# Output hand-off of the second-to-last batch in the final pipeline step, across the scalar, vector and GpSimd queues

A Trainium2 kernel in raw Bass, reviewed for correctness before it was run.

## The reference

~~~python
import numpy as np
import jax
import jax.numpy as jnp
def _softmax(x, axis=-1):
    return jax.nn.softmax(x, axis=axis)
def _gelu(x):
    return jax.nn.gelu(x, approximate=True)
def _silu(x):
    return jax.nn.silu(x)
def _sigmoid(x):
    return jax.nn.sigmoid(x)
def _layernorm(x, axis=-1, eps=1e-05):
    m = jnp.mean(x, axis=axis, keepdims=True)
    v = jnp.var(x, axis=axis, keepdims=True)
    return (x - m) / jnp.sqrt(v + eps)
def _scatter_add(tgt, idx, src, axis=0):
    return tgt.at[idx].add(src)
def _segment_sum(src, seg, n):
    return jax.ops.segment_sum(src, seg, n)
kernel_name = 'mk_xattn_seq_d1_seqx_r4_860e7f'
def setup_inputs(seed: int=0):
    np.random.seed(seed)
    _w = jnp.asarray
    def _rec_inputs():
        import jax
        import jax.numpy as jnp
        _rk = jax.random.key(seed)
        x = -0.000296 + 1 * jax.random.normal(jax.random.fold_in(_rk, 1), (8, 256, 320), jnp.float32)
        _lenS = 256 - jax.random.randint(jax.random.fold_in(_rk, 7), (8,), 0, max(1, 256 // 4) + 1, jnp.int32)
        _lenS2 = 120 - jax.random.randint(jax.random.fold_in(_rk, 8), (8,), 0, max(1, 120 // 4) + 1, jnp.int32)
        _ctx_2048P = jax.random.normal(jax.random.fold_in(_rk, 11), (8, 16, 512), jnp.float32)
        _ctx_2048c = jax.random.dirichlet(jax.random.fold_in(_rk, 511), 0.3 * jnp.ones((16,), jnp.float32), (8, 120))
        _ctx_2048t = jnp.einsum('bsk,bkd->bsd', _ctx_2048c, _ctx_2048P)
        _ctx_2048t = _ctx_2048t * jax.lax.rsqrt(jnp.mean(jnp.square(_ctx_2048t)) + 1e-12) * 0.953939
        ctx_2048 = 0.00118529 + 0.99962 * (_ctx_2048t + 0.3 * jax.random.normal(jax.random.fold_in(_rk, 611), (8, 120, 512), jnp.float32))
        fside_Bx4x4_0 = jax.random.uniform(jax.random.fold_in(_rk, 12), (8, 4, 4), jnp.float32, 0.0, 0.981965)
        return (x, ctx_2048, fside_Bx4x4_0)
    x, ctx_2048, fside_Bx4x4_0 = _rec_inputs()
    def _L0_xattn_setup():
        import jax, jax.numpy as jnp
        import numpy as np
        HEADS = 20
        NUM_IP_TOKENS = 4
        NUM_DUMMY_TOKENS = 4
        IP_SCALE = 1.0
        ASPECT_RATIO = 1.0
        NEG = -10000.0
        def _grid_hw(seq_len, aspect_ratio):
            width = int((seq_len / aspect_ratio) ** 0.5)
            height = seq_len // width
            while width * height != seq_len:
                if width * height < seq_len:
                    width += 1
                else:
                    width -= 1
                height = seq_len // width
            return (height, width)
        def _sdpa(q, k, v, mask=None):
            dh = q.shape[-1]
            scores = jnp.einsum('bhqd,bhkd->bhqk', q, k) / jnp.sqrt(jnp.asarray(dh, q.dtype))
            if mask is not None:
                scores = scores + mask
            probs = jax.nn.softmax(scores, axis=-1)
            return jnp.einsum('bhqk,bhkd->bhqd', probs, v)
        def _split_heads(x, heads):
            b, l, d = x.shape
            return x.reshape(b, l, heads, d // heads).transpose(0, 2, 1, 3)
        def _merge_heads(x):
            b, h, l, dh = x.shape
            return x.transpose(0, 2, 1, 3).reshape(b, l, h * dh)
        def _ip_mask(bbox, batch_size, seq_len, dtype):
            M = bbox.shape[1]
            height, width = _grid_hw(seq_len, ASPECT_RATIO)
            x = jnp.linspace(0.0, 1.0, width, dtype=dtype)
            y = jnp.linspace(0.0, 1.0, height, dtype=dtype)
            yg, xg = jnp.meshgrid(y, x, indexing='ij')
            xg = xg.reshape(-1)
            yg = yg.reshape(-1)
            x1, y1, x2, y2 = (bbox[..., 0:1], bbox[..., 1:2], bbox[..., 2:3], bbox[..., 3:4])
            inside = (xg >= x1) & (xg <= x2) & (yg >= y1) & (yg <= y2)
            ip_mask = jnp.where(inside, 0.0, NEG).astype(dtype)
            ip_mask = jnp.transpose(ip_mask, (0, 2, 1))[:, None]
            ip_mask = jnp.repeat(ip_mask, NUM_IP_TOKENS // M, axis=-1)
            dummy = jnp.where(jnp.any(inside, axis=1), NEG, 0.0).astype(dtype)
            dummy = jnp.repeat(dummy[:, None, :, None], NUM_DUMMY_TOKENS, axis=-1)
            return jnp.concatenate([dummy, ip_mask], axis=-1)
        key = jax.random.key(seed)
        ks = jax.random.split(key, 12)
        B, S, D, C = (4, 1024, 320, 512)
        text_len, M = (77, 4)
        hidden_states = jax.random.normal(ks[0], (B, S, D), jnp.float32)
        encoder_hidden_states = jax.random.normal(ks[1], (B, text_len + NUM_IP_TOKENS + NUM_DUMMY_TOKENS, C), jnp.float32)
        p1 = jax.random.uniform(ks[2], (B, M, 2), jnp.float32)
        p2 = jax.random.uniform(ks[3], (B, M, 2), jnp.float32)
        bbox = jnp.concatenate([jnp.minimum(p1, p2), jnp.maximum(p1, p2)], axis=-1)
        s = 0.02
        w_q = jax.random.normal(ks[4], (D, D), jnp.float32) * s
        w_k = jax.random.normal(ks[5], (C, D), jnp.float32) * s
        w_v = jax.random.normal(ks[6], (C, D), jnp.float32) * s
        w_k_ip = jax.random.normal(ks[7], (C, D), jnp.float32) * s
        w_v_ip = jax.random.normal(ks[8], (C, D), jnp.float32) * s
        w_out = jax.random.normal(ks[9], (D, D), jnp.float32) * s
        b_out = jnp.zeros((D,), jnp.float32)
        return {'hidden_states': hidden_states, 'encoder_hidden_states': encoder_hidden_states, 'bbox': bbox, 'w_q': w_q, 'w_k': w_k, 'w_v': w_v, 'w_k_ip': w_k_ip, 'w_v_ip': w_v_ip, 'w_out': w_out, 'b_out': b_out}
    _L0_xattn_all = _L0_xattn_setup()
    _L0_xattn_in = {k: v for k, v in _L0_xattn_all.items() if k in ('w_q', 'w_k', 'w_v', 'w_k_ip', 'w_v_ip', 'w_out', 'b_out')}
    del _L0_xattn_all
    return {'x': x, 'ctx_2048': ctx_2048, 'fside_Bx4x4_0': fside_Bx4x4_0, 'L0_xattn_w_q': _L0_xattn_in['w_q'], 'L0_xattn_w_k': _L0_xattn_in['w_k'], 'L0_xattn_w_v': _L0_xattn_in['w_v'], 'L0_xattn_w_k_ip': _L0_xattn_in['w_k_ip'], 'L0_xattn_w_v_ip': _L0_xattn_in['w_v_ip'], 'L0_xattn_w_out': _L0_xattn_in['w_out'], 'L0_xattn_b_out': _L0_xattn_in['b_out']}
def reference(x, ctx_2048, fside_Bx4x4_0, L0_xattn_w_q, L0_xattn_w_k, L0_xattn_w_v, L0_xattn_w_k_ip, L0_xattn_w_v_ip, L0_xattn_w_out, L0_xattn_b_out):
    import jax
    import jax.numpy as jnp
    def _L0_xattn_ref(hidden_states, encoder_hidden_states, bbox, w_q, w_k, w_v, w_k_ip, w_v_ip, w_out, b_out):
        import jax, jax.numpy as jnp
        import numpy as np
        HEADS = 20
        NUM_IP_TOKENS = 4
        NUM_DUMMY_TOKENS = 4
        IP_SCALE = 1.0
        ASPECT_RATIO = 1.0
        NEG = -10000.0
        def _grid_hw(seq_len, aspect_ratio):
            width = int((seq_len / aspect_ratio) ** 0.5)
            height = seq_len // width
            while width * height != seq_len:
                if width * height < seq_len:
                    width += 1
                else:
                    width -= 1
                height = seq_len // width
            return (height, width)
        def _sdpa(q, k, v, mask=None):
            dh = q.shape[-1]
            scores = jnp.einsum('bhqd,bhkd->bhqk', q, k) / jnp.sqrt(jnp.asarray(dh, q.dtype))
            if mask is not None:
                scores = scores + mask
            probs = jax.nn.softmax(scores, axis=-1)
            return jnp.einsum('bhqk,bhkd->bhqd', probs, v)
        def _split_heads(x, heads):
            b, l, d = x.shape
            return x.reshape(b, l, heads, d // heads).transpose(0, 2, 1, 3)
        def _merge_heads(x):
            b, h, l, dh = x.shape
            return x.transpose(0, 2, 1, 3).reshape(b, l, h * dh)
        def _ip_mask(bbox, batch_size, seq_len, dtype):
            M = bbox.shape[1]
            height, width = _grid_hw(seq_len, ASPECT_RATIO)
            x = jnp.linspace(0.0, 1.0, width, dtype=dtype)
            y = jnp.linspace(0.0, 1.0, height, dtype=dtype)
            yg, xg = jnp.meshgrid(y, x, indexing='ij')
            xg = xg.reshape(-1)
            yg = yg.reshape(-1)
            x1, y1, x2, y2 = (bbox[..., 0:1], bbox[..., 1:2], bbox[..., 2:3], bbox[..., 3:4])
            inside = (xg >= x1) & (xg <= x2) & (yg >= y1) & (yg <= y2)
            ip_mask = jnp.where(inside, 0.0, NEG).astype(dtype)
            ip_mask = jnp.transpose(ip_mask, (0, 2, 1))[:, None]
            ip_mask = jnp.repeat(ip_mask, NUM_IP_TOKENS // M, axis=-1)
            dummy = jnp.where(jnp.any(inside, axis=1), NEG, 0.0).astype(dtype)
            dummy = jnp.repeat(dummy[:, None, :, None], NUM_DUMMY_TOKENS, axis=-1)
            return jnp.concatenate([dummy, ip_mask], axis=-1)
        B, S, D = hidden_states.shape
        residual = hidden_states
        end_pos = encoder_hidden_states.shape[1] - (NUM_IP_TOKENS + NUM_DUMMY_TOKENS)
        text = encoder_hidden_states[:, :end_pos]
        ip_h = encoder_hidden_states[:, end_pos:]
        q = _split_heads(hidden_states @ w_q, HEADS)
        k = _split_heads(text @ w_k, HEADS)
        v = _split_heads(text @ w_v, HEADS)
        out_text = _sdpa(q, k, v)
        out_text = _merge_heads(out_text)
        mask_ip = _ip_mask(bbox, B, S, hidden_states.dtype)
        k_ip = _split_heads(ip_h @ w_k_ip, HEADS)
        v_ip = _split_heads(ip_h @ w_v_ip, HEADS)
        out_ip = _merge_heads(_sdpa(q, k_ip, v_ip, mask=mask_ip))
        out = out_text + IP_SCALE * out_ip
        out = out @ w_out + b_out
        out = out + residual
        return out
    x = _L0_xattn_ref(x, ctx_2048, fside_Bx4x4_0, L0_xattn_w_q, L0_xattn_w_k, L0_xattn_w_v, L0_xattn_w_k_ip, L0_xattn_w_v_ip, L0_xattn_w_out, L0_xattn_b_out)
    return x
_drawn_inputs = setup_inputs
def setup_inputs(seed=0):
    import zlib
    import numpy as np
    out = dict(_drawn_inputs(seed))
    spreads = {'L0_xattn_b_out': (0.0, 0.1)}
    factors = {'L0_xattn_w_q': 5.564, 'L0_xattn_w_k': 8.0, 'L0_xattn_w_k_ip': 6.296}
    for name, (base, spread) in spreads.items():
        noise = np.random.default_rng([zlib.crc32(name.encode()), seed]).standard_normal(out[name].shape)
        drawn = base * np.exp(spread * noise) if base else spread * noise
        out[name] = jnp.asarray(drawn.astype(out[name].dtype))
    for name, factor in factors.items():
        out[name] = (out[name] * factor).astype(out[name].dtype)
    return out
~~~

## The kernel before

This version passed the check below.

Parts that the change does not touch are left out, as marked.

~~~python
from contextlib import ExitStack
import concourse.bass as bass
from concourse import mybir
F32 = mybir.dt.float32
F32R = mybir.dt.float32r
ALU = mybir.AluOpType
ACT = mybir.ActivationFunctionType
X = mybir.AxisListType.X
P = 128
B, S, D, C = 8, 256, 320, 512
H, DH = 20, 16
TEXT, IP = 112, 8
KEYS = TEXT + IP
BOX = IP // 2
GRID = 16
PAIRS = H // 2
QT = S // P
CC = C // P
XC = 3
DP = XC * P
GROUP = 4
GROUPS = H // GROUP
HPC = P // DH
SCALE = float(DH) ** -0.5
NEG = -10000.0 / SCALE
STACK = 3 * 32
SHIFT = 4
IDENT = 0
XG = IDENT + P
YG = XG + 1
NEG_SECOND = YG + QT
NEG_LOWER = NEG_SECOND + 1
SHIFT_ROWS = NEG_LOWER + 1
SUM_COLS = SHIFT_ROWS + 2
BLOCK = SUM_COLS + 3 * 32
CONSTS = BLOCK + DP
# ... lines 37 to 58 left out
def build(nc, xT, x, ctxT, ctx_ipT, bbox, wq, wk, wv, wk_ip, wv_ip, w_out, b_out, consts, out):
    ctx = ExitStack()
    with ctx:
        def sb(name, shape, dt=F32):
            return ctx.enter_context(nc.sbuf_tensor(name, shape, dt))
        def sem(name):
            return ctx.enter_context(nc.semaphore(name))
        k_dram = nc.dram_tensor("k_dram", (2, PAIRS, 2, DH, B, KEYS), F32, kind="Internal").ap()
        vip_dram = nc.dram_tensor("vip_dram", (IP, B, DP), F32, kind="Internal").ap()
        q_dram = nc.dram_tensor("q_dram", (2, 2, DP // 32, 32, S), F32, kind="Internal").ap()
        shift_dram = nc.dram_tensor("shift_dram", (2, 2, PAIRS, S), F32, kind="Internal").ap()
# ... lines 70 to 127 left out
        bank = [ctx.enter_context(nc.psum_tensor(f"bank{i}", [P, 512], F32)) for i in range(8)]
# ... lines 129 to 155 left out
        log_done, seed_done, zr_done, rz_done = (sem(n) for n in ("log_done", "seed_done", "zr_done", "rz_done"))
        ot_done, on_done, onh_done, onl_done = (sem(n) for n in ("ot_done", "on_done", "onh_done", "onl_done"))
        out_ready, xb_done, y_done, y_stored = (sem(n) for n in ("out_ready", "xb_done", "y_done", "y_stored"))
        splits = []
# ... lines 160 to 164 left out
        K_SPLIT = len(splits)
        splits.append((wq_in, 16, wq_h[:], wq_l[:], w_raw[:, 0, 0:XC, :]))
        Q_SPLIT = len(splits)
        splits.append((wv_in, 16, wv_h[:], wv_l[:], w_raw[:, 1, :, 0:D]))
        V_SPLIT = len(splits)
        splits.append((vip_w_in, 16, wkip_h[:], wkip_l[:], ctx_raw[:, :, 0:DP]))
        VIP_SPLIT = len(splits)
# ... lines 172 to 524 left out
                image_out(b, 1)
                both(8)
                both(9)
                pe.wait_ge(oi_done, 2 * b + 1)
                transpose_max(c)
                if exists(b - 1):
                    pe.wait_ge(oi_done, 2 * b + 2)
                    project_out(b - 1, 0)
                    pe.wait_ge(sl_done, c + 1)
                    project_out(b - 1, 1)
                for chunk in (1, 2):
                    text_out(b, k, chunk)
                    text_sums(b, k, chunk)
            def last_step(b, k):
                score_b(b, k, 4)
                score_b(b, k, 5)
                text_out(b, k, 0)
                image_out(b, 0)
                image_out(b, 1)
                score_b(b, k, 6)
                score_b(b, k, 7)
                text_sums(b, k, 0)
                pe.wait_ge(oi_done, 2 * b + 2)
                project_out(b - 1, 0)
                score_b(b, k, 8)
                project_out(b - 1, 1)
                score_b(b, k, 9)
                text_sums(b, k, 1)
                text_sums(b, k, 2)
                text_out(b, k, 1)
                text_out(b, k, 2)
            pe.wait_ge(high, Q_SPLIT)
            pe.wait_ge(low, Q_SPLIT)
            pe.wait_ge(kl_done, 1)
            project_q(0)
            pe.wait_ge(high, V_SPLIT)
            pe.wait_ge(low, V_SPLIT)
            pe.wait_ge(kl_done, 7)
            for b in range(3):
                project_v(b)
            pe.wait_ge(ql_done, 2)
            image_values()
            project_v(3)
            pe.wait_ge(vipn_done, 1)
            project_q(1)
            for n in range(2 * GROUPS):
                score_a(0, 0, n)
                if n % 2 and n < 8:
                    project_v(4 + n // 2)
            pe.wait_ge(ql_done, 4)
            pe.wait_ge(va_done, B)
            pe.wait_ge(con_in, 16)
            transpose_max(0)
            pe.wait_ge(low, len(splits))
            pe.wait_ge(ones_set, 4)
            every_step(pe, step)
            pe.wait_ge(oi_done, 2 * B)
            for j in range(XC):
                for t in range(QT):
                    project_out(B - 1, t, [j])
        @block.scalar
        def _(act):
            copy = nc.scalar.copy
            nc.scalar.preload_act_table_set("natural_log_exp_and_others")
            def split(n):
                loaded, count, hi, _, raw = splits[n]
                act.wait_ge(loaded, count)
                copy(hi, raw).then_inc(high, 1)
            def split_x(c):
                act.wait_ge(x_in, 16 * (c + 1))
                copy(x_h[:], x_raw[:]).then_inc(xh_done, 1)
            for n in range(K_SPLIT):
                split(n)
            split_x(0)
            split(Q_SPLIT - 1)
            split(V_SPLIT - 1)
            act.wait_ge(k_ready, 1)
            for m in range(XC):
                mm = copy(kc_h[m][:, :, TEXT:KEYS],
                          spare[0][:, 64 * m:64 * m + 64].rearrange("p (n b) -> p b n", b=B))
            mm.then_inc(kh_done, 1)
            for m in range(XC):
                for half in range(2):
                    act.wait_ge(k_ready, 2 * m + half + 2)
                    copy(kc_h[m][:, 4 * half:4 * half + 4, 0:TEXT],
                         bank[2 * m + half][:, 0:448].rearrange("p (b n) -> p b n", b=4)).then_inc(kh_done, 1)
            split(VIP_SPLIT - 1)
            split(VIP_SPLIT)
            def high_q(c, part):
                act.wait_ge(q_ready, 2 * c + part + 1)
                if part == 0 and not (isinstance(c, int) and c == 0):
                    act.wait_ge(q_stored, 32 * c)
                if part == 0:
                    copy(q_h[:, 0:2, :], spare[0][:].rearrange("p (m n) -> p m n", m=2)).then_inc(qh_done, 1)
                else:
                    copy(q_h[:, 2, :], spare[1][:, 0:S]).then_inc(qh_done, 1)
            def values(c, k):
                if not (isinstance(c, int) and c < 2):
                    act.wait_ge(oz_ready, XC * (c - 1))
                src = v_all[:, c]
                copy(v[k][:, 0:16:2, 0:DH], src[:, 0:16:2, :])
                copy(v[k][:, 1:16:2, DH:32], src[:, 1:16:2, :])
                copy(v[k][:, 16:H, 0:DH], src[:, 16:H, :])
                copy(v[k][:, 16:H, DH:32], src[:, 16:H, :]).then_inc(v_done, 1)
            def high_shift(c):
                act.wait_ge(shift_ready, c + 1)
                if not (isinstance(c, int) and c == 0):
                    act.wait_ge(shift_stored, 16 * c)
                copy(shift[:, 0], spare[1][0:H, 0:S]).then_inc(sh_done, 1)
            def image_exp(c):
                act.wait_ge(ipd_done, c + 1)
                if not (isinstance(c, int) and c == 0):
                    act.wait_ge(ipp_done, c)
                nc.scalar.activation(ipe[:], ipd[:], ACT.Exp, scale=SCALE).then_inc(ipe_done, 1)
            def probabilities(b, p):
                act.wait_ge(b_ready, PAIRS * b + p + 1)
                if p in (0, 4, 8) and not (isinstance(b, int) and b == 0):
                    act.wait_ge(oz_ready, XC * (b - 1) + p // 4 + 1)
                nc.scalar.activation(probs[:, p, :], b_banks(b)[p % len(b_banks(b))][0:TEXT, :], ACT.Exp,
                                     scale=SCALE).then_inc(p_done, 1)
            def high_ip(b, k, part):
                act.wait_ge(ipt_ready, 2 * b + part + 1)
                if part == 0:
                    if not (isinstance(b, int) and b == 0):
                        act.wait_ge(oip_ready, 2 * b)
                    copy(pip[0:64, 2, :], ip_bank(b, k, 0)[0:64, 0:S]).then_inc(pih_done, 1)
                else:
                    copy(pip[0:64, 0:2, :],
                         ip_bank(b, k, 1)[0:64, :].rearrange("p (m n) -> p m n", m=2)).then_inc(pih_done, 1)
            def image_part(b, part):
                act.wait_ge(oip_ready, 2 * b + part + 1)
                if part == 0:
                    if not (isinstance(b, int) and b == 0):
                        act.wait_ge(on_done, XC * b)
                    copy(oi[:, 0:2, :], spare[1][:].rearrange("p (m n) -> p m n", m=2)).then_inc(oi_done, 1)
                else:
                    copy(oi[:, 2, :], spare[0][:, 0:S]).then_inc(oi_done, 1)
            def high_out(b, c):
                act.wait_ge(on_done, XC * b + c + 1)
                if c == 0 and not (isinstance(b, int) and b == 0):
                    act.wait_ge(out_ready, QT * b)
                copy(on_h[:, c, :], on[:, c, :]).then_inc(onh_done, 1)
            def seed(b, k, c):
                turn = (k + c) % 2
                if sums_apart(b, c):
                    act.wait_ge(z_ready, c)
                else:
                    act.wait_ge(oz_ready, XC * b + c + 1)
                if isinstance(b, int) and b == 0 and c == 0:
                    act.wait_ge(k_stored, 16 * 4 * XC)
                if c == 2 or not (isinstance(b, int) and b == 0):
                    act.wait_ge(ot_done, XC * b + c - 1)
                nc.scalar.activation(log_z[:, turn, :], sums(b, k, c), ACT.Ln).then_inc(log_done, 1)
                act.wait_ge(log_done, XC * b + c + 1)
                nc.scalar.activation(rz[:, turn, :], log_z[:, turn, :], ACT.Exp, scale=-1.0).then_inc(seed_done, 1)
            def step(b, k):
                c = b + 1
                if exists(b + 2):
                    high_q(b + 2, 0)
                    if exists(b - 1):
                        high_out(b - 1, 1)
                    high_q(b + 2, 1)
                if exists(b - 1):
                    probabilities(b, 0)
                    probabilities(b, 1)
                if not exists(c):
                    last_step(b, k)
                    return
                high_ip(b, k, 0)
                high_ip(b, k, 1)
                if not exists(b - 1):
                    probabilities(b, 0)
                    probabilities(b, 1)
                if not exists(b + 2):
                    high_out(b - 1, 1)
                probabilities(b, 2)
                probabilities(b, 3)
                if exists(b - 1):
                    high_out(b - 1, 2)
                if exists(b + 3):
                    act.wait_ge(q_ready, 2 * (b + 3))
                    split_x(b + 3)
                probabilities(b, 4)
                values(c, 1 - k)
                probabilities(b, 5)
                seed(b, k, 0)
                probabilities(b, 6)
                image_part(b, 0)
                probabilities(b, 7)
                image_part(b, 1)
                probabilities(b, 8)
                probabilities(b, 9)
                high_shift(c)
                image_exp(c)
                seed(b, k, 1)
                high_out(b, 0)
                seed(b, k, 2)
            def last_step(b, k):
                probabilities(b, 2)
                probabilities(b, 3)
                high_ip(b, k, 0)
                high_ip(b, k, 1)
                high_out(b - 1, 1)
                probabilities(b, 4)
                probabilities(b, 5)
                probabilities(b, 6)
                high_out(b - 1, 2)
                image_part(b, 0)
                image_part(b, 1)
                probabilities(b, 7)
                probabilities(b, 8)
                probabilities(b, 9)
                for chunk in range(XC):
                    seed(b, k, chunk)
                for chunk in range(XC):
                    high_out(b, chunk)
            def copy_v(b):
                act.wait_ge(va_ready, b + 1)
                copy(v_all[:, b], v_bank[b % 4][0:TEXT, 0:D].rearrange("p (h d) -> p h d", h=H)).then_inc(va_done, 1)
            high_q(0, 0)
            high_q(0, 1)
            act.wait_ge(q_ready, 2)
            split_x(1)
            act.wait_ge(high, len(splits))
            act.wait_ge(low, len(splits))
            for b in range(3):
                copy_v(b)
            act.wait_ge(vipn_ready, 1)
            copy(vipn[:], spare[1][0:B * IP, 0:DP]).then_inc(vipn_done, 1)
            copy_v(3)
            high_q(1, 0)
            high_q(1, 1)
            for b in range(4, B):
                copy_v(b)
            act.wait_ge(q_ready, 4)
            split_x(2)
            act.wait_ge(va_done, B)
            act.wait_ge(zeroed, 4)
            values(0, 0)
            high_shift(0)
            image_exp(0)
            every_step(act, step)
        @block.vector
        def _(dve):
            sub = lambda o, a, b: nc.vector.tensor_tensor(o, a, b, ALU.subtract)
            def split_x(c):
                dve.wait_ge(xh_done, c + 1)
                nc.vector.scalar_tensor_tensor(x_l[:, 2, :], x_h[:, 2, :], con[:, NEG_LOWER:NEG_LOWER + 1],
                                               x_raw[:, 2, :], ALU.mult, ALU.add).then_inc(xl_done, 1)
            def split(n):
                _, _, hi, lo, raw = splits[n]
                dve.wait_ge(high, n + 1)
                sub(lo, raw, hi).then_inc(low, 1)
            for n in range(K_SPLIT):
                split(n)
            dve.wait_ge(con_in, 16)
            split_x(0)
            dve.wait_ge(box_in, 16)
            steps = 0
            def chained(ins):
                nonlocal steps
                steps += 1
                ins.then_inc(mask_step, 1)
                dve.wait_ge(mask_step, steps)
            for t in range(QT):
                xg, yg = con[:, XG:XG + 1], con[:, YG + t:YG + t + 1]
                o = inside[:, t]
                chained(nc.vector.tensor_scalar(o, box[:, :, :, 0], xg, None, ALU.is_le))
                chained(nc.vector.scalar_tensor_tensor(o, box[:, :, :, 1], yg, o, ALU.is_le, ALU.mult))
                chained(nc.vector.scalar_tensor_tensor(o, box[:, :, :, 2], xg, o, ALU.is_ge, ALU.mult))
                chained(nc.vector.scalar_tensor_tensor(o, box[:, :, :, 3], yg, o, ALU.is_ge, ALU.mult))
                chained(nc.vector.tensor_reduce(some[:, t], o, X, ALU.max))
                nc.vector.tensor_scalar(mask[:, t, :, 0:BOX], some[:, t].unsqueeze(2).to_broadcast([P, B, BOX]),
                                        NEG, None, ALU.mult)
                nc.vector.tensor_scalar(mask[:, t, :, BOX:IP], o, -NEG, NEG, ALU.mult, ALU.add).then_inc(mask_ready, 1)
            split(Q_SPLIT - 1)
            split(V_SPLIT - 1)
            dve.wait_ge(kh_done, 1)
            for m in range(XC):
                ins = sub(kc_l[m][:, :, TEXT:KEYS], spare[0][:, 64 * m:64 * m + 64].rearrange("p (n b) -> p b n", b=B),
                          kc_h[m][:, :, TEXT:KEYS])
            ins.then_inc(kl_done, 1)
            for m in range(XC):
                for half in range(2):
                    b4 = slice(4 * half, 4 * half + 4)
                    dve.wait_ge(kh_done, 2 * m + half + 2)
                    sub(kc_l[m][:, b4, 0:TEXT], bank[2 * m + half][:, 0:448].rearrange("p (b n) -> p b n", b=4),
                        kc_h[m][:, b4, 0:TEXT]).then_inc(kl_done, 1)
            split(VIP_SPLIT - 1)
            dve.wait_ge(mask_ready, QT)
            def low_q(c, part):
                dve.wait_ge(qh_done, 2 * c + part + 1)
                if part == 0:
                    sub(q_l[:, 0:2, :], spare[0][:].rearrange("p (m n) -> p m n", m=2), q_h[:, 0:2, :]).then_inc(ql_done, 1)
                else:
                    sub(q_l[:, 2, :], spare[1][:, 0:S], q_h[:, 2, :]).then_inc(ql_done, 1)
            def read_a(c, n):
                t, g = n // GROUPS, n % GROUPS
                heads = slice(GROUP * g, GROUP * (g + 1))
                dve.wait_ge(a_ready, 2 * GROUPS * c + n + 1)
                if n == 0 and not (isinstance(c, int) and c == 0):
                    dve.wait_ge(shift_ready, c)
                    dve.wait_ge(ipd_done, c)
                s = a_bank[n % 2][:, 0:GROUP * KEYS].rearrange("p (h n) -> p h n", h=GROUP)
                nc.vector.tensor_reduce(negmax[:, t, :, 2 * g:2 * g + 2].rearrange("p a q -> p q a"),
                                        s[:, :, 0:TEXT].rearrange("p (q a) n -> p q a n", a=2), X, ALU.max,
                                        negate=True).then_inc(a_max, 1)
                nc.vector.tensor_tensor(ips[:, t, heads, :], s[:, :, TEXT:KEYS],
                                        mask[:, t, c, :].unsqueeze(1).to_broadcast([P, GROUP, IP]),
                                        ALU.add).then_inc(a_used, 1)
            def image_max(c):
                dve.wait_ge(a_used, 2 * GROUPS * (c + 1))
                nc.vector.tensor_reduce(ipm[:], ips[:], X, ALU.max).then_inc(ipm_done, 1)
            def low_shift(c):
                dve.wait_ge(sh_done, c + 1)
                sub(shift[:, 1], spare[1][0:H, 0:S], shift[:, 0]).then_inc(sl_done, 1)
            def image_sum(c):
                dve.wait_ge(ipe_done, c + 1)
                nc.vector.tensor_reduce(ipz[:], ipe[:], X, ALU.add).then_inc(ipz_done, 1)
                dve.wait_ge(ipz_done, c + 1)
                if not (isinstance(c, int) and c == 0):
                    dve.wait_ge(ipp_done, c)
                nc.vector.reciprocal(ipr[:], ipz[:]).then_inc(ipr_done, 1)
            def low_ip(b, k, part):
                dve.wait_ge(pih_done, 2 * b + part + 1)
                if part == 0:
                    sub(pip[64:P, 2, :], ip_bank(b, k, 0)[0:64, 0:S], pip[0:64, 2, :]).then_inc(pil_done, 1)
                else:
                    sub(pip[64:P, 0:2, :], ip_bank(b, k, 1)[0:64, :].rearrange("p (m n) -> p m n", m=2),
                        pip[0:64, 0:2, :]).then_inc(pil_done, 1)
            def normalise(b, k, c):
                dve.wait_ge(seed_done, XC * b + c + 1)
                r, turn = XC * b + c, (k + c) % 2
                nc.vector.tensor_tensor(zr[:], sums(b, k, c), rz[:, turn, :], ALU.mult).then_inc(zr_done, 1)
                dve.wait_ge(zr_done, r + 1)
                nc.vector.scalar_tensor_tensor(rz[:, turn, :], zr[:], -2.0, rz[:, turn, :],
                                               ALU.add, ALU.mult).then_inc(rz_done, 1)
                dve.wait_ge(rz_done, r + 1)
                if c == 0 and not (isinstance(b, int) and b == 0):
                    dve.wait_ge(on_done, XC * b)
                dve.wait_ge(oz_ready, r + 1)
                nc.vector.scalar_tensor_tensor(ot[:, c, :], oz_bank[turn][:, 0:S], -1.0, rz[:, turn, :],
                                               ALU.mult, ALU.mult).then_inc(ot_done, 1)
            def add_image(b, c):
                dve.wait_ge(ot_done, XC * b + c + 1)
                dve.wait_ge(oi_done, 2 * b + 1 + c // 2)
                nc.vector.tensor_tensor(on[:, c, :], ot[:, c, :], oi[:, c, :], ALU.add).then_inc(on_done, 1)
            def low_out(b, c):
                dve.wait_ge(onh_done, XC * b + c + 1)
                sub(on_l[:, c, :], on[:, c, :], on_h[:, c, :]).then_inc(onl_done, 1)
            def last_chunk_out(b):
                dve.wait_ge(onh_done, XC * (b + 1))
                if not (isinstance(b, int) and b == 0):
                    dve.wait_ge(out_ready, QT * b)
                nc.vector.scalar_tensor_tensor(on_l[:, 2, :], on_h[:, 2, :], con[:, NEG_SECOND:NEG_SECOND + 1],
                                               on[:, 2, :], ALU.mult, ALU.add).then_inc(onl_done, 1)
            def add_residual(b, t):
                dve.wait_ge(out_ready, QT * b + t + 1)
                if t == 0:
                    dve.wait_ge(xb_done, b + 1)
                    if not (isinstance(b, int) and b == 0):
                        dve.wait_ge(y_stored, 16 * b)
                nc.vector.tensor_tensor(y[:, t, :], spare[t][:, 0:D], xb[:, t, :], ALU.add).then_inc(y_done, 1)
            def step(b, k):
                c = b + 1
                reads = [n for n in range(2 * GROUPS) if exists(c)]
                def some_a(n):
                    for _ in range(n):
                        if reads:
                            read_a(c, reads.pop(0))
                some_a(2)
                low_ip(b, k, 0)
                some_a(1)
                low_ip(b, k, 1)
                some_a(1)
                if exists(b + 2):
                    low_q(b + 2, 0)
                    low_q(b + 2, 1)
                some_a(1)
                if exists(b - 1):
                    last_chunk_out(b - 1)
                some_a(5)
                if exists(c):
                    image_max(c)
                    low_shift(c)
                if exists(b + 3):
                    split_x(b + 3)
                if exists(b - 1):
                    add_residual(b - 1, 0)
                    add_residual(b - 1, 1)
                normalise(b, k, 0)
                if exists(c):
                    image_sum(c)
                    normalise(b, k, 1)
                    normalise(b, k, 2)
                else:
                    add_image(b, 0)
                    normalise(b, k, 1)
                    low_out(b, 0)
                    add_image(b, 1)
                    normalise(b, k, 2)
                    low_out(b, 1)
                    add_image(b, 2)
            def ones(k):
                dve.wait_ge(zeroed, k + 4)
                for ab in range(2):
                    nc.vector.tensor_copy(
                        ks[k][STACK:STACK + SHIFT, :, ab, :],
                        con[STACK:STACK + SHIFT, SHIFT_ROWS + ab:SHIFT_ROWS + ab + 1].unsqueeze(2)
                        .to_broadcast([SHIFT, PAIRS, KEYS])).then_inc(ones_set, 1)
            low_q(0, 0)
            low_q(0, 1)
            split(VIP_SPLIT)
            split_x(1)
            ones(0)
            ones(1)
            low_q(1, 0)
            low_q(1, 1)
            for n in range(2 * GROUPS):
                read_a(0, n)
            image_max(0)
            low_shift(0)
            split_x(2)
            image_sum(0)
            every_step(dve, step)
            last_chunk_out(B - 1)
            add_residual(B - 1, 0)
            add_residual(B - 1, 1)
        @block.gpsimd
        def _(pool):
            sub = lambda o, a, b: nc.gpsimd.tensor_tensor(o, a, b, ALU.subtract)
            for tile in (v[0], v[1], ipp, ks[0]):
                nc.gpsimd.memset(tile[:].bitcast(F32) if tile is ks[0] else tile[:], 0.0).then_inc(zeroed, 1)
            def split_x(c):
                pool.wait_ge(xh_done, c + 1)
                sub(x_l[:, 0:2, :], x_raw[:, 0:2, :], x_h[:, 0:2, :]).then_inc(xl_done, 1)
            def image_values(c):
                pool.wait_ge(vr_first_in if isinstance(c, int) and c == 0 else vr_in, 32)
                if not (isinstance(c, int) and c == 0):
                    pool.wait_ge(vip_done, c)
                nc.gpsimd.tensor_tensor(vm[:], vr[:, c], con[:, BLOCK:BLOCK + DP], ALU.mult).then_inc(vm_done, 1)
                if not (isinstance(c, int) and c == 0):
                    pool.wait_ge(oip_ready, 2 * c)
                pool.wait_ge(vm_done, c + 1)
                nc.gpsimd.tensor_tensor(vip_h[:], vm[:], con[:, BLOCK:BLOCK + DP], ALU.mult).then_inc(viph_done, 1)
                pool.wait_ge(viph_done, c + 1)
                sub(vip_l[:], vm[:], vip_h[:]).then_inc(vip_done, 1)
            def image_shift(c):
                pool.wait_ge(ipm_done, c + 1)
                if not (isinstance(c, int) and c == 0):
                    pool.wait_ge(ipe_done, c)
                nc.gpsimd.tensor_tensor(ipd[:], ips[:], ipm[:].unsqueeze(3).to_broadcast([P, QT, H, IP]),
                                        ALU.subtract).then_inc(ipd_done, 1)
            def image_norm(c):
                pool.wait_ge(ipr_done, c + 1)
                if not (isinstance(c, int) and c == 0):
                    pool.wait_ge(ipt_ready, 2 * c)
                nc.gpsimd.tensor_tensor(ipp[:, :, 0:H, :], ipe[:], ipr[:].unsqueeze(3).to_broadcast([P, QT, H, IP]),
                                        ALU.mult).then_inc(ipp_done, 1)
            def residual(b):
                pool.wait_ge(xres_in, 16 * (b + 1))
                if not (isinstance(b, int) and b == 0):
                    pool.wait_ge(y_done, QT * b)
                else:
                    pool.wait_ge(bias_in, 16)
                nc.gpsimd.tensor_tensor(xb[:], x_res[:], bias[:].unsqueeze(1).to_broadcast([P, QT, D]),
                                        ALU.add).then_inc(xb_done, 1)
            def output(b, c):
                pool.wait_ge(ot_done, XC * b + c + 1)
                pool.wait_ge(oi_done, 2 * b + 1 + c // 2)
                if c == 0 and not (isinstance(b, int) and b == 0):
                    pool.wait_ge(onl_done, XC * b)
                nc.gpsimd.tensor_tensor(on[:, c, :], ot[:, c, :], oi[:, c, :], ALU.add).then_inc(on_done, 1)
                if c < 2:
                    pool.wait_ge(onh_done, XC * b + c + 1)
                    sub(on_l[:, c, :], on[:, c, :], on_h[:, c, :]).then_inc(onl_done, 1)
            def step(b, k):
                if exists(b + 3):
                    split_x(b + 3)
                if exists(b + 1):
                    image_values(b + 1)
                    image_shift(b + 1)
                    output(b, 0)
                    image_norm(b + 1)
                    output(b, 1)
                    output(b, 2)
                residual(b)
            split_x(0)
            pool.wait_ge(k_ready, 7)
            nc.gpsimd.memset(ks[1][:].bitcast(F32), 0.0).then_inc(zeroed, 1)
            split_x(1)
            split_x(2)
            image_shift(0)
            image_norm(0)
            image_values(0)
            every_step(pool, step)
def kernel(x, ctx_2048, fside_Bx4x4_0, L0_xattn_w_q, L0_xattn_w_k, L0_xattn_w_v, L0_xattn_w_k_ip,
           L0_xattn_w_v_ip, L0_xattn_w_out, L0_xattn_b_out):
    import numpy as np
    import concourse.bacc as bacc
    from concourse.bass_utils import run_bass_kernel_spmd
    x, ctx_all, box = (np.ascontiguousarray(a) for a in (x, ctx_2048, fside_Bx4x4_0))
    wq, wk, wv, wk_ip, wv_ip, w_out, b_out = (np.ascontiguousarray(a) for a in (
        L0_xattn_w_q, L0_xattn_w_k, L0_xattn_w_v, L0_xattn_w_k_ip, L0_xattn_w_v_ip, L0_xattn_w_out, L0_xattn_b_out))
    def by_chunk(rows):
        return np.ascontiguousarray(rows.reshape(-1, P, rows.shape[1]).transpose(1, 0, 2))
    def padded(w):
        return np.pad(w, ((0, 0), (0, DP - D)))
    rows = np.r_[0:D, 2 * P:D]
    out_rows = np.r_[0:2 * P, np.concatenate([np.r_[h * DH:(h + 1) * DH, h * DH:(h + 1) * DH] for h in range(16, H)])]
    xT = x.transpose(0, 2, 1)[:, rows, :].reshape(B, XC, P, S).transpose(0, 2, 1, 3)
    arrays = {
        "xT": xT,
        "x": x,
        "ctxT": by_chunk(ctx_all[:, :TEXT].reshape(B * TEXT, C).T),
        "ctx_ipT": by_chunk(np.tile(ctx_all[:, TEXT:].transpose(2, 1, 0).reshape(C, IP * B), (1, 2))),
        "bbox": box.reshape(B * BOX * 4),
        "wq": by_chunk(padded(wq)[rows]),
        "wk": by_chunk(padded(wk)),
        "wv": by_chunk(wv),
        "wk_ip": by_chunk(padded(wk_ip)),
        "wv_ip": by_chunk(wv_ip[:, out_rows]),
        "w_out": by_chunk(w_out[out_rows]),
        "b_out": b_out,
        "consts": constants(),
    }
    nc = bacc.Bacc("TRN2", target_bir_lowering=False, num_devices=1)
    args = []
    for name, a in arrays.items():
        arrays[name] = a = np.ascontiguousarray(a)
        args.append(nc.dram_tensor(name, a.shape, mybir.dt.from_np(a.dtype), kind="ExternalInput").ap())
    args.append(nc.dram_tensor("out", (B, S, D), F32, kind="ExternalOutput").ap())
    build(nc, *args)
    r = run_bass_kernel_spmd(nc, [arrays], core_ids=[0])
    return r.results[0]["out"]
~~~

## The change

In the last step there are no further score reads, so the vector engine is idle early on. The change uses that time to add the image part to text chunk 2 of batch B-2, which GpSimd used to do at the end of its own step. The scalar engine then rounds chunks 1 and 2 of that batch earlier, around the `high_ip` copies, so that the output projection of B-2 can start sooner. A wait on `on_done` keeps the vector engine's addition behind GpSimd's two.

~~~diff
--- before.py
+++ after.py
@@ -721,15 +721,15 @@
                 seed(b, k, 2)
             def last_step(b, k):
                 probabilities(b, 2)
                 probabilities(b, 3)
+                high_out(b - 1, 1)
                 high_ip(b, k, 0)
                 high_ip(b, k, 1)
-                high_out(b - 1, 1)
+                high_out(b - 1, 2)
                 probabilities(b, 4)
                 probabilities(b, 5)
                 probabilities(b, 6)
-                high_out(b - 1, 2)
                 image_part(b, 0)
                 image_part(b, 1)
                 probabilities(b, 7)
                 probabilities(b, 8)
@@ -891,8 +891,11 @@
                 def some_a(n):
                     for _ in range(n):
                         if reads:
                             read_a(c, reads.pop(0))
+                if not exists(c):
+                    dve.wait_ge(on_done, XC * (b - 1) + 2)
+                    add_image(b - 1, 2)
                 some_a(2)
                 low_ip(b, k, 0)
                 some_a(1)
                 low_ip(b, k, 1)
@@ -1006,9 +1009,10 @@
                     image_shift(b + 1)
                     output(b, 0)
                     image_norm(b + 1)
                     output(b, 1)
-                    output(b, 2)
+                    if exists(b + 2):
+                        output(b, 2)
                 residual(b)
             split_x(0)
             pool.wait_ge(k_ready, 7)
             nc.gpsimd.memset(ks[1][:].bitcast(F32), 0.0).then_inc(zeroed, 1)
~~~

## The check

The check is the build for the chip, then a run in the instruction-level simulator with its race detector on. The run must end, and the outputs must be finite and agree with the reference within bounds. The ways it can end:

A. it passes
B. a data race: two accesses to the same memory (SBUF, PSUM or DRAM) that nothing orders, a PSUM bank conflict among them
C. a semaphore race: a wait that different increments can meet, or an increment or clear that is not ordered with a wait and can change what the wait sees
D. deadlock or hang: instructions wait on each other for ever, whether the build finds the cycle, the simulator stops, or the run times out
E. NaN or inf turns up in an output or on the way
F. wrong values: finite, but they differ from the reference by more than the check allows
G. a read of memory that was never written or still holds another tile's data, or an access out of bounds
H. the build refuses the kernel: no space, an operand or instruction that the hardware rules do not allow, or a check of the builder such as low-precision accumulation
I. the chip stops the program with an error

## The review, before the run

The changed code runs once, with b = 7 on DVE and ACT and b = 6 on Pool. `exists(c)` fails on DVE only for b = 7, and `exists(b + 2)` fails on Pool inside that branch only for b = 6. Chunk 2 of batch 6 is therefore added exactly once.

**`on_done` counts: safe.** Pool raises it to 19 and 20 for batch 6. DVE waits `dve.wait_ge(on_done, XC * (b - 1) + 2)`, which is 20, and then makes it 21. ACT's `high_out(6, 2)` and `image_part(7, 0)` and DVE's `normalise(7, k, 0)` wait for 21. The two engines' increments are ordered.

**`on[:, 2, :]`: safe.** Its old readers are `high_out(5, 2)` and `last_chunk_out(5)`. Pool's `output(6, 0)` waits `onl_done` 18 before raising `on_done`, so DVE's wait for 20 covers both.

**`ot` and `oi`: safe.** `add_image(6, 2)` waits `ot_done` 21 and `oi_done` 14, both produced in step 6. `oi` is overwritten only after `on_done` 21. `ot` is overwritten later by DVE itself, behind the same count.

**Deadlock: none found.** `on_done` 20 needs `image_norm(7)` and `normalise(6, k, 1)`, whose DVE inputs are issued in step 6. `high_out(6, 1)` ahead of `high_ip` needs only those, and `high_out(6, 2)` needs only the new DVE add. DVE's first old wait, `pih_done` 15, already depended on `image_norm(7)`.

**`on[:, 1, :]` and `on_l[:, 1, :]` reused for batch 7: safe.** `add_residual(6, 0)` waits `xb_done` 7. Pool's `residual(6)` follows its chunk-1 subtraction, so DVE's later writes are ordered behind it. `out_ready` covers the PE reads.

**`onl_done`: the doubtful place.** Two engines increment it for batch 6. Pool makes two increments, in `sub(on_l[:, c, :], ...)` for c = 0 and 1. DVE makes the third in `last_chunk_out(6)`.

Before the change, Pool issued `output(6, 2)` after the chunk-1 subtraction. The chain was Pool subtraction (`onl_done` 20), Pool add (`on_done` 21), ACT `high_out(6, 2)` (`onh_done` 21), DVE `last_chunk_out` (`onl_done` 21). The removed Pool add carried that order.

Now `on_done` 21 comes from DVE, which has waited only for Pool's chunk-1 **add**. Pool's chunk-1 subtraction comes later, after `pool.wait_ge(onh_done, XC * b + c + 1)`, which is 20. From ACT's `high_out(6, 1)` two branches run free of each other:
- Pool: wait `onh_done` 20, subtract, `onl_done` +1.
- ACT: `high_ip` twice, `high_out(6, 2)`. Then DVE: wait `onh_done` 21, `last_chunk_out`, `onl_done` +1.

DVE's other waits before that point do not close the gap. `pih_done` 15 and 16 reach back to `image_norm(7)`, which precedes the subtraction. `out_ready` 12 belongs to batch 5. `xb_done` 7 would order it but is waited later, in `add_residual`.

The consequence depends on PE's wait in `project_out`, which is not shown. Its chunk argument, as in `project_out(B - 1, t, [j])`, suggests waits of the form XC·b + j + 1. A wait for 20 can then be met by Pool chunk 0 plus either Pool chunk 1 or DVE chunk 2. In the second case PE may read `on_l[:, 1, :]` while Pool is still writing it. If a full call waits only for 21, all three increments are needed and nothing is wrong.

By likely timing Pool finishes well before DVE gets there, so the values should be right. A detector that goes by ordering would still object to the wait.

**Shapes and numerics: unchanged.** It is the same fp32 addition on another engine, using the existing `add_image`. No new operand shape or PSUM access appears.

Least trust: the order of Pool's chunk-1 and DVE's chunk-2 increments of `onl_done` for batch 6.

A 0.33, B 0.07, C 0.54, D 0.03, E 0.005, F 0.01, G 0.005, H 0.005, I 0.005.

Forecast: C

## The result

The version failed with a semaphore race.

~~~text
SemaphoreRace: PE (I-1791) waits for semaphore $173 onl_done >= 20, which can be met by Pool (I-3505) (incremented it to 20) and also by DVE (I-3210) (incremented it to 21): on hardware the wait may pass after either.
~~~

## The repair

A later version passed the same check. Against the failing version:

~~~diff
--- before.py
+++ after.py
@@ -898,18 +898,20 @@
                 some_a(2)
                 low_ip(b, k, 0)
                 some_a(1)
                 low_ip(b, k, 1)
                 some_a(1)
                 if exists(b + 2):
                     low_q(b + 2, 0)
                     low_q(b + 2, 1)
                 some_a(1)
+                if not exists(c):
+                    dve.wait_ge(onl_done, XC * (b - 1) + 2)
                 if exists(b - 1):
                     last_chunk_out(b - 1)
                 some_a(5)
                 if exists(c):
                     image_max(c)
                     low_shift(c)
                 if exists(b + 3):
                     split_x(b + 3)
                 if exists(b - 1):
~~~

## Why

**The fault.** `onl_done` is raised three times per batch. For batch 6 it starts at 18. Pool raises it after each of its two subtractions in `output(6, 0)` and `output(6, 1)`. DVE raises it once, in `last_chunk_out(6)`. The wait in the message is for 20, which is XC·6 + 2, so it asks for chunk 1 of batch 6. The count is correct only if Pool's two increments come before DVE's.

In the earlier version, no wait on `onl_done` enforced that order. It came from Pool's program order and a chain through ACT:

- Pool issued the chunk-1 `sub(on_l[:, c, :], on[:, c, :], on_h[:, c, :])`.
- Pool then issued the chunk-2 add, which took `on_done` to 21.
- ACT's `high_out(6, 2)` waits `on_done` 21 and takes `onh_done` to 21.
- DVE's `last_chunk_out(6)` waits `onh_done` 21.

The change moves the chunk-2 add to DVE. Pool now has `if exists(b + 2):` in front of `output(b, 2)`, which skips it for b = 6. DVE runs `dve.wait_ge(on_done, XC * (b - 1) + 2)`, a wait for 20, and then `add_image(b - 1, 2)`.

In `output`, however, `on_done` 20 is raised by Pool's chunk-1 **add**. The subtraction comes after it, behind a further wait for `onh_done` 20. DVE therefore waits for the wrong Pool instruction.

After `high_out(6, 1)` two branches run with nothing between them:

- Pool passes `onh_done` 20, subtracts and raises `onl_done`.
- ACT runs `high_out(6, 2)`, then DVE runs `last_chunk_out(6)` and raises `onl_done`.

In the simulated run Pool reached 20 and DVE reached 21. With the other order, DVE's increment would make 20, and PE would pass with Pool's subtraction outstanding. That is the tool's complaint. By these counts I-3505 is Pool's chunk-1 subtraction and I-3210 is `last_chunk_out(6)`.

**The repair.** It adds these lines ahead of `last_chunk_out(b - 1)`:

`if not exists(c):`
`dve.wait_ge(onl_done, XC * (b - 1) + 2)`

They take effect only for b = 7, as a wait for 20. DVE has not yet made its own batch-6 increment there, so only Pool's two can lift the count from 18 to 20. The new wait has a single meaning, and it puts Pool's subtraction before DVE's increment.

PE's wait for 20 can then be met only by Pool's work. This restores the lost order in execution, so it is a cure and not a silencing of the check. It adds no cycle: Pool's subtraction needs `high_out(6, 1)`, and the later version passed.

**Not involved.** The moved `high_out` lines on ACT are not what lost the order. With the old ACT order, DVE would still make `on_done` 21 without waiting for Pool's subtraction. That variant is not run. The `on_done` wait is sound for its own purpose, which is ordering the increments of `on_done`.

**Not settled.** `project_out` is among the lines left out, so which call and chunk I-1791 belongs to is inferred from the number 20. No run shows the increments in the bad order.

## On a chip

It could do harm: if DVE's increment landed first, PE could pass its wait and use `on_l[:, 1, :]` while it still held batch 5's low part or was being written, giving a slightly wrong output for batch 6 with no error. This rests on the code and on the Trainium skill's "Trainium Architecture — The Big Picture", which says engines run in parallel and are ordered only through semaphores; the PE read itself is in lines left out. No run shows how likely that order is, and the simulated run had Pool first.

## The review in hindsight

The review named the fault, the semaphore, both engines and the letter. The deciding step was to ask what the deleted instruction had been ordering: "The removed Pool add carried that order." It then separated Pool's chunk-1 add, which `on_done` 20 proves, from the subtraction behind it, which nothing proves. It also checked DVE's other waits and noted that `xb_done` 7 would have ordered the two but comes too late.

It left open whether PE waits for 20 or only for 21. That wait is in lines not shown, and the message confirms 20.

One printed line could have strengthened the case. PE's `last_step` waits `oi_done` 2·7 + 2 = 16 before `project_out(6, 0)`. ACT raises that count only after `high_out(6, 2)` in its own program order. So `onh_done` 21, the last thing DVE needs from ACT, is issued before PE reaches its projection, and DVE's increment is a real rival for the wait.

## What to carry to other kernels

When an instruction moves from one engine to another, list what its old place in the queue ordered, not only what it reads and writes. Here the moved add also ordered two increments of a different semaphore, one issued before it on Pool and one made after it on DVE. Where two engines raise one semaphore, check that for every waited value only one set of increments can reach it. A wait on a producer's first signal says nothing about what that engine does afterwards.
